# DLRM forward pass: embedding gather, pairwise dot products, MLP, top layer

A Trainium2 kernel in raw Bass, and a series of changes to it. Each change is traced through the code, then its result is given.

The kernel works through 2048 samples as 32 units of 64, four units to a round, in eight rounds. GPSIMD gathers embedding rows by indirect DMA into `emb`, and for the units in `BY_HAND` the sync queue fetches the last chunk row by row into `by_hand`. PE transposes the rows into two `rowsT_ps` banks, the vector and scalar engines copy even and odd field pairs into `embT`, and PE forms the pairwise products in `gram_ps`, which the same two engines copy into `gram`. PE also runs three MLP layers and the top layer through `mlp_ps`, whose results go through `out_sb` to the output. The vector engine zeroes `w_tri`, the sync queue loads the triangle rows of `wt` into it and copies them to `w_gram`, and semaphores order all engines and DMAs.

## The inputs

The reference program's inputs, by name, type and shape:

~~~text
r_dense_features: float32 [2048, 13]
r_sparse_features: int32 [2048, 26]
L0_rec_tables: float32 [26, 12500, 64]
L0_rec_W0: float32 [13, 512]
L0_rec_b0: float32 [512]
L0_rec_W1: float32 [512, 256]
L0_rec_b1: float32 [256]
L0_rec_W2: float32 [256, 64]
L0_rec_b2: float32 [64]
L0_rec_Wt: float32 [389, 256]
L0_rec_bt: float32 [256]
~~~

## The kernel

This version passes the check below.

~~~python
import concourse.bass as bass
from concourse import mybir
from contextlib import ExitStack
def bass_dlrm_forward(
    nc: bass.Bass,
    dense: bass.AP,
    sparse: bass.AP,
    tables: bass.AP,
    w0: bass.AP,
    b0: bass.AP,
    w1: bass.AP,
    b1: bass.AP,
    w2: bass.AP,
    b2: bass.AP,
    wt: bass.AP,
    bt: bass.AP,
    out: bass.AP,
):
    fp32 = mybir.dt.float32
    i32 = mybir.dt.int32
    u32 = mybir.dt.uint32
    ALU = mybir.AluOpType
    ACT = mybir.ActivationFunctionType
    P = 128
    B, ND = dense.shape
    F = sparse.shape[1]
    VOCAB, EMB = tables.shape[1], tables.shape[2]
    H0, H1, H2 = w0.shape[1], w1.shape[1], w2.shape[1]
    NO = wt.shape[1]
    US = 64
    NU = B // US
    NP = NU // 2
    UR = 4
    ROUNDS = NU // UR
    RS = UR * US
    NK = F // 2
    FP = 32
    SQ = P // FP
    NG = US // SQ
    HG = NG // 2
    NS = F // SQ + 1
    CHUNKS = [range(0, 8), range(8, 12), range(12, NK)]
    LAST = len(CHUNKS) - 1
    BANK = [0, 1, 0]
    BY_HAND = [4, 7, 10, 14, 17, 20, 23, 27, 30]
    LOADED = 32
    ROW = EMB * 4
    def col(t, g):
        return SQ * t + g - 2
    def first_slot(g):
        return 0 if col(0, g) > 0 else 1
    sparse_v = sparse.rearrange("(h s t) f -> s h t f", h=2, t=NP)
    out_v = out.rearrange("(m t) o -> m t o", t=NP)
    dense_v = dense.rearrange("(m t) d -> m t d", t=NP)
    tables_v = tables.rearrange("f v e -> (f v) e")
    tables_bytes = tables.rearrange("f v e -> (f v e)").bitcast(mybir.dt.uint8)
    ctx = ExitStack()
    with ctx:
        def sb(name, shape, dt=fp32):
            return ctx.enter_context(nc.sbuf_tensor(name, shape, dt))
        def pb(name, shape, dt=fp32):
            return ctx.enter_context(nc.psum_tensor(name, shape, dt))
        def sem(name):
            return ctx.enter_context(nc.semaphore(name))
        ident = sb("ident", [P, P])
        raw_idx = sb("raw_idx", [P, 2, NP, F], i32)
        wrap = sb("wrap", [P, NU, NK])
        capped = sb("capped", [P, NU, NK])
        wrapped = sb("wrapped", [P, NU, NK])
        field_base = sb("field_base", [P, 1, NK], i32)
        by_hand = sb("by_hand", [P, len(BY_HAND), EMB])
        hand_raw = sb("hand_raw", [NU, US, 2], i32)
        hand_wrap = sb("hand_wrap", [NU, US, 2])
        hand_capped = sb("hand_capped", [NU, US, 2])
        hand_wrapped = sb("hand_wrapped", [NU, US, 2])
        hand_row = sb("hand_row", [NU, US, 2])
        hand_off = sb("hand_off", [NU, 2 * US], u32)
        row_idx = sb("row_idx", [P, NU, NK], u32)
        emb = sb("emb", [P, UR, NK, EMB])
        embT = sb("embT", [P, 2, US, FP])
        gram = sb("gram", [P, 2, NS, P])
        x_sb = sb("x_sb", [P, NP, ND])
        xT = sb("xT", [ND, NP, P])
        w0_sb = sb("w0_sb", [ND, H0])
        w1_sb = sb("w1_sb", [P, H0 // P, H1])
        w2_sb = sb("w2_sb", [P, H1 // P, H2])
        b0_sb = sb("b0_sb", [P, H0 // P])
        b1_sb = sb("b1_sb", [P, H1 // P])
        b2_sb = sb("b2_sb", [H2, 1])
        wd_sb = sb("wd_sb", [H2 + 1, NO])
        w_tri = sb("w_tri", [FP, F - 1, NO])
        w_gram = sb("w_gram", [P, NS, NO])
        h0 = sb("h0", [P, H0 // P, RS])
        h1 = sb("h1", [P, H1 // P, RS])
        h2 = sb("h2", [H2 + 1, RS])
        out_sb = sb("out_sb", [P, 2, NO])
        rowsT_ps = [pb(f"rowsT_ps_{i}", [P, 4, 2, US]) for i in range(2)]
        gram_ps = pb("gram_ps", [P, NG, P])
        mlp_ps = [pb(f"mlp_ps{i}", [P, 512]) for i in range(2)]
        zeros_set = sem("zeros_set")
        ident_ready = sem("ident_ready")
        base_ready = sem("base_ready")
        idx_in = [sem("idx_in_first"), sem("idx_in_rest")]
        idx_step = sem("idx_step")
        idx_ready = sem("idx_ready")
        later_ready = sem("later_ready")
        hand_idx_in = sem("hand_idx_in")
        hand_idx_step = sem("hand_idx_step")
        hand_idx_ready = sem("hand_idx_ready")
        by_hand_in = [sem(f"by_hand_in_{i}") for i in range(len(BY_HAND))]
        tri_zeroed = sem("tri_zeroed")
        consts_set = sem("consts_set")
        x_in = sem("x_in")
        xT_in_psum = sem("xT_in_psum")
        xT_ready = sem("xT_ready")
        mlp_w_in = sem("mlp_w_in")
        tri_in = sem("tri_in")
        w_top_in = sem("w_top_in")
        rows_in = [[sem(f"rows_in_{j}_{c}") for c in range(len(CHUNKS))] for j in range(UR)]
        rowsT_in_psum = [sem(f"rowsT_in_psum_{c}") for c in range(len(CHUNKS))]
        embT_even = [sem(f"embT_even_{c}") for c in range(len(CHUNKS))]
        embT_odd = [sem(f"embT_odd_{c}") for c in range(len(CHUNKS))]
        gram_in_psum = sem("gram_in_psum")
        gram_evac_dve = sem("gram_evac_dve")
        gram_evac_act = sem("gram_evac_act")
        l0_in_psum = sem("l0_in_psum")
        l1_in_psum = sem("l1_in_psum")
        l2_in_psum = sem("l2_in_psum")
        h0_ready = sem("h0_ready")
        h1_ready = sem("h1_ready")
        h2_ready = sem("h2_ready")
        top_in_psum = [sem(f"top_in_psum_{q}") for q in range(2)]
        out_ready = [sem(f"out_ready_{q}") for q in range(2)]
        stored = [sem(f"stored_{q}") for q in range(2)]
        PARTS = [(0, UR), (UR, NU)]
        def tri_row(i):
            return H2 + i * (F - 1) - i * (i - 1) // 2
        def rowsT_evac(copy, c, odd, j):
            ks = CHUNKS[c]
            m = len(ks[odd::2])
            dst = embT[0:EMB, j % 2, :, 0:F].rearrange("p s (k x) -> p k x s", x=2)
            return copy(dst[:, ks.start + odd:ks.stop:2],
                        rowsT_ps[BANK[c]][odd * EMB:(odd + 1) * EMB, 0:m])
        BLOCKS = [(s, g) for s in range(SQ) for g in range(SQ)]
        DVE_BLOCKS, ACT_BLOCKS = BLOCKS[:8], BLOCKS[8:]
        def gram_evac(copy, blocks, j, half):
            q, c0, a0, a1 = j // 2, (j % 2) * US, half * HG, (half + 1) * HG
            for s, g in blocks:
                t0 = first_slot(g)
                src = s * (F - 1) + col(t0, g) - 1
                last = copy(
                    gram[FP * g:FP * (g + 1), q, t0:NS, c0 + a0 * SQ + s:c0 + a1 * SQ:SQ],
                    gram_ps[FP * s:FP * (s + 1), a0:a1, src:src + SQ * (NS - t0 - 1) + 1:SQ].rearrange("p a t -> p t a"))
            return last
        def wait_if_any(eng, semaphore, count):
            if not isinstance(count, int) or count > 0:
                eng.wait_ge(semaphore, count)
        block = ctx.enter_context(nc.Block())
        @block.sync
        def _(sp):
            sp.dma_start(raw_idx[0:US, :, 0:UR // 2, :], sparse_v[:, :, 0:UR // 2, :]).then_inc(idx_in[0], 16)
            for x in range(2):
                sp.dma_start(raw_idx[x * US:(x + 1) * US, :, UR // 2:NP, :], sparse_v[:, :, UR // 2:NP, :]).then_inc(
                    idx_in[1], 16)
            for h in range(2):
                sp.dma_start(hand_raw[h * NP:(h + 1) * NP, :, :], sparse_v[:, h, :, F - 2:F].rearrange(
                    "s t x -> t s x")).then_inc(hand_idx_in, 16)
            sp.dma_start(w1_sb[:, :, :], w1.rearrange("(c p) n -> p c n", p=P)).then_inc(mlp_w_in, 16)
            sp.dma_start(w2_sb[:, :, :], w2.rearrange("(c p) n -> p c n", p=P)).then_inc(mlp_w_in, 16)
            sp.dma_start(wd_sb[0:H2, :], wt[0:H2, :]).then_inc(w_top_in, 16)
            sp.dma_start(wd_sb[H2:H2 + 1, :], bt.rearrange("(a n) -> a n", a=1)).then_inc(w_top_in, 16)
            sp.wait_ge(tri_zeroed, 1)
            for i in range(F - 1):
                n = F - 1 - i
                sp.dma_start(w_tri[i:i + 1, i:F - 1, :],
                             wt[tri_row(i):tri_row(i) + n, :].rearrange("(a j) n -> a j n", a=1)).then_inc(tri_in, 16)
            def fetch_rows(i, first, stop):
                n = BY_HAND[i]
                at = n % 2 * NP + n // 2
                for c0 in range(first, stop, LOADED):
                    _, offs = nc.values_load_multi_w_load_instructions(
                        hand_off[at:at + 1, c0:c0 + LOADED], engines=[sp.engine], min_val=0,
                        max_val=(F * VOCAB - 1) * ROW,
                        skip_runtime_bounds_check_because="DVE has clamped the rows to their tables")
                    for c, off in enumerate(offs, c0):
                        row = c % 2 * US + c // 2
                        sp.dma_start(by_hand[row:row + 1, i, :].bitcast(mybir.dt.uint8),
                                     tables_bytes[bass.ds(off, ROW)].rearrange("(a e) -> a e", a=1)
                                     ).then_inc(by_hand_in[i], 16)
            sp.wait_ge(hand_idx_ready, 1)
            fetch_rows(0, 0, 64)
            sp.wait_ge(tri_in, 16 * (F - 1))
            for g in range(SQ):
                t0 = first_slot(g)
                sp.dma_start(w_gram[FP * g:FP * (g + 1), t0:NS, :],
                             w_tri[:, col(t0, g) - 1:F - 1:SQ, :]).then_inc(w_top_in, 16)
            fetch_rows(0, 64, P)
            for i in range(1, len(BY_HAND)):
                fetch_rows(i, 0, P)
            for q in range(2):
                sp.wait_ge(stored[q], 16 * ROUNDS)
        @block.gpsimd
        def _(pool):
            for x in range(2):
                nc.gpsimd.iota(field_base[x * US:(x + 1) * US, 0, :], pattern=[[2 * VOCAB, NK]],
                               base=x * VOCAB, channel_multiplier=0).then_inc(base_ready, 1)
            pool.wait_ge(base_ready, 2)
            pool.wait_ge(zeros_set, 1)
            nc.gpsimd.affine_select(out=ident[:, :], in_=ident[:, :], pattern=[[-1, P]], base=0,
                                    channel_multiplier=1, compare_op=ALU.not_equal, fill=1.0).then_inc(ident_ready, 1)
            def gather(r, j):
                wait_if_any(pool, rowsT_in_psum[LAST], r * UR + j + 1 - UR)
                if r == 1 and j == 0:
                    pool.wait_ge(later_ready, 1)
                nc.gpsimd.nop(nofuse=True)
                for c, ks in enumerate(CHUNKS):
                    if c == LAST and r * UR + j in BY_HAND:
                        continue
                    for k in ks:
                        nc.gpsimd.indirect_dma_start(
                            emb[:, j, k, :], None, tables_v[:, :],
                            bass.IndirectOffsetOnAxis(ap=row_idx[:, r * UR + j, k:k + 1], axis=0),
                        ).then_inc(rows_in[j][c], 16)
            pool.wait_ge(idx_ready, 1)
            for r in range(ROUNDS):
                for j in range(UR):
                    gather(r, j)
        @block.vector
        def _(dve):
            nc.vector.memset(ident[:, :], 0.0).then_inc(zeros_set, 1)
            nc.vector.memset(w_gram[:, 0, :], 0.0)
            steps = [0]
            for part, (u0, u1) in enumerate(PARTS):
                if part == 1:
                    nc.vector.memset(w_tri[:, :, :], 0.0).then_inc(tri_zeroed, 1)
                dve.wait_ge(idx_in[part], 32)
                halves = [(slice(x * US, (x + 1) * US),
                           raw_idx[x * US:(x + 1) * US, :, u0 // 2:u1 // 2, x:F:2].rearrange("s h t k -> s t h k"))
                          for x in range(2)]
                def by_unit(buf, rows):
                    return buf[rows, u0:u1, :].rearrange("s (t h) k -> s t h k", h=2)
                for rows, raw in halves:
                    nc.vector.tensor_scalar(by_unit(wrap, rows), raw, 0.0, float(VOCAB), ALU.is_lt, ALU.mult)
                    last = nc.vector.tensor_scalar(by_unit(capped, rows), raw, float(VOCAB - 1), None, ALU.min)
                last.then_inc(idx_step, 1)
                dve.wait_ge(idx_step, 2 * part + 1)
                nc.vector.tensor_tensor(wrapped[:, u0:u1, :], capped[:, u0:u1, :], wrap[:, u0:u1, :],
                                        ALU.add).then_inc(idx_step, 1)
                dve.wait_ge(idx_step, 2 * part + 2)
                if part == 0:
                    dve.wait_ge(base_ready, 2)
                dst = row_idx[:, u0:u1, :]
                nc.vector.scalar_tensor_tensor(
                    out=dst, in0=wrapped[:, u0:u1, :], scalar=0.0,
                    in1=field_base[:, :, :].to_broadcast([P, u1 - u0, NK]), op0=ALU.max,
                    op1=ALU.add).then_inc(idx_ready if part == 0 else later_ready, 1)
            dve.wait_ge(hand_idx_in, 32)
            nc.vector.tensor_scalar(hand_wrap[:, :, :], hand_raw[:, :, :], 0.0, float(VOCAB), ALU.is_lt, ALU.mult)
            nc.vector.tensor_scalar(hand_capped[:, :, :], hand_raw[:, :, :], float(VOCAB - 1), None,
                                    ALU.min).then_inc(hand_idx_step, 1)
            dve.wait_ge(hand_idx_step, 1)
            nc.vector.tensor_tensor(hand_wrapped[:, :, :], hand_capped[:, :, :], hand_wrap[:, :, :],
                                    ALU.add).then_inc(hand_idx_step, 1)
            dve.wait_ge(hand_idx_step, 2)
            for x in range(2):
                last = nc.vector.tensor_scalar(hand_row[:, :, x], hand_wrapped[:, :, x], 0.0,
                                               float((F - 2 + x) * VOCAB), ALU.max, ALU.add)
            last.then_inc(hand_idx_step, 1)
            dve.wait_ge(hand_idx_step, 3)
            nc.vector.tensor_scalar(hand_off[:, :], hand_row[:, :, :].rearrange("n s x -> n (s x)"), float(ROW),
                                    None, ALU.mult).then_inc(hand_idx_ready, 1)
            nc.vector.memset(embT[:, :, :, :], 0.0)
            nc.vector.memset(gram[:, :, 0, :], 0.0)
            nc.vector.memset(h2[H2:H2 + 1, :], 1.0).then_inc(consts_set, 1)
            dve.wait_ge(consts_set, 1)
            def embT_evac(r, j):
                n = r * UR + j
                wait_if_any(dve, gram_in_psum, (n - 1) * 2)
                for c in range(len(CHUNKS)):
                    dve.wait_ge(rowsT_in_psum[c], n + 1)
                    rowsT_evac(nc.vector.tensor_copy, c, 0, j).then_inc(embT_even[c], 1)
            def gram_blocks(r, j):
                if j % 2 == 0:
                    wait_if_any(dve, top_in_psum[j // 2], r)
                for half in range(2):
                    dve.wait_ge(gram_in_psum, (r * UR + j) * 2 + half + 1)
                    gram_evac(nc.vector.tensor_copy, DVE_BLOCKS, j, half).then_inc(gram_evac_dve, 1)
            def out_evac(r, q):
                dve.wait_ge(top_in_psum[q], r + 1)
                wait_if_any(dve, stored[q], r * 16)
                nc.vector.tensor_copy(out_sb[:, q, :], mlp_ps[q][:, 0:NO]).then_inc(out_ready[q], 1)
            def vector_round(r, first=False):
                for j in range(UR):
                    embT_evac(r, j)
                    if j == 0 and not first:
                        out_evac(r - 1, 1)
                    if j == 3:
                        out_evac(r, 0)
                    gram_blocks(r, j)
            vector_round(0, first=True)
            for r in range(1, ROUNDS):
                vector_round(r)
            out_evac(ROUNDS - 1, 1)
        @block.scalar
        def _(act):
            act.dma_start(raw_idx[US:P, :, 0:UR // 2, :], sparse_v[:, :, 0:UR // 2, :]).then_inc(idx_in[0], 16)
            act.dma_start(x_sb[:, :, :], dense_v).then_inc(x_in, 16)
            act.dma_start(w0_sb[:, :], w0).then_inc(mlp_w_in, 16)
            with nc.allow_non_contiguous_dma(reason="bias columns"):
                act.dma_start(b0_sb[:, :], b0.rearrange("(c p) -> p c", p=P)).then_inc(mlp_w_in, 16)
                act.dma_start(b1_sb[:, :], b1.rearrange("(c p) -> p c", p=P)).then_inc(mlp_w_in, 16)
                act.dma_start(b2_sb[:, :], b2.rearrange("(p c) -> p c", c=1)).then_inc(mlp_w_in, 16)
            for i in range(4):
                act.wait_ge(xT_in_psum, i + 1)
                nc.scalar.copy(xT[:, 4 * i:4 * i + 4, :], rowsT_ps[i % 2][0:ND, :, :, :]).then_inc(xT_ready, 1)
            act.wait_ge(consts_set, 1)
            act.wait_ge(mlp_w_in, 96)
            def embT_evac(r, j):
                n = r * UR + j
                wait_if_any(act, gram_in_psum, (n - 1) * 2)
                for c in range(len(CHUNKS)):
                    if len(CHUNKS[c]) > 1:
                        act.wait_ge(rowsT_in_psum[c], n + 1)
                        rowsT_evac(nc.scalar.copy, c, 1, j).then_inc(embT_odd[c], 1)
            def gram_blocks(r, j):
                if j % 2 == 0:
                    wait_if_any(act, top_in_psum[j // 2], r)
                for half in range(2):
                    act.wait_ge(gram_in_psum, (r * UR + j) * 2 + half + 1)
                    gram_evac(nc.scalar.copy, ACT_BLOCKS, j, half).then_inc(gram_evac_act, 1)
            def l0_evac(r):
                for half in range(2):
                    act.wait_ge(l0_in_psum, r * 2 + half + 1)
                    for m in range(2):
                        c = 2 * half + m
                        last = nc.scalar.activation(h0[:, c, :], mlp_ps[half][:, m * RS:(m + 1) * RS], ACT.Relu,
                                                    bias=b0_sb[:, c:c + 1])
                last.then_inc(h0_ready, 1)
            def l1_evac(r):
                act.wait_ge(l1_in_psum, r + 1)
                for m in range(2):
                    last = nc.scalar.activation(h1[:, m, :], mlp_ps[0][:, m * RS:(m + 1) * RS], ACT.Relu,
                                                bias=b1_sb[:, m:m + 1])
                last.then_inc(h1_ready, 1)
            def l2_evac(r):
                act.wait_ge(l2_in_psum, r + 1)
                nc.scalar.activation(h2[0:H2, :], mlp_ps[1][0:H2, 0:RS], ACT.Relu,
                                     bias=b2_sb[:, 0:1]).then_inc(h2_ready, 1)
            def store(r, q):
                act.wait_ge(out_ready[q], r + 1)
                act.dma_start(out_v[:, bass.ds(r * 2 + q, 1), :], out_sb[:, q:q + 1, :]).then_inc(stored[q], 16)
            def scalar_round(r, first=False):
                embT_evac(r, 0)
                if not first:
                    store(r - 1, 0)
                gram_blocks(r, 0)
                embT_evac(r, 1)
                if not first:
                    store(r - 1, 1)
                l0_evac(r)
                gram_blocks(r, 1)
                l1_evac(r)
                embT_evac(r, 2)
                l2_evac(r)
                gram_blocks(r, 2)
                embT_evac(r, 3)
                gram_blocks(r, 3)
            scalar_round(0, first=True)
            for r in range(1, ROUNDS):
                scalar_round(r)
            store(ROUNDS - 1, 0)
            store(ROUNDS - 1, 1)
        @block.tensor
        def _(pe):
            pe.wait_ge(ident_ready, 1)
            pe.wait_ge(x_in, 16)
            for t in range(NP):
                i, u = t // 4, t % 4
                if u == 0 and i >= 2:
                    pe.wait_ge(xT_ready, i - 1)
                last = nc.tensor.transpose(rowsT_ps[i % 2][0:ND, u, :, :], x_sb[:, t, :], ident[:, :])
                if u == 3:
                    last.then_inc(xT_in_psum, 1)
            pe.wait_ge(xT_ready, 4)
            pe.wait_ge(mlp_w_in, 96)
            pe.wait_ge(consts_set, 1)
            def mlp_l0(r):
                for half in range(2):
                    wait_if_any(pe, out_ready[half], r)
                    nc.tensor.nop(nofuse=True)
                    for m in range(2):
                        c = 2 * half + m
                        last = nc.tensor.matmul(mlp_ps[half][:, m * RS:(m + 1) * RS], w0_sb[:, c * P:(c + 1) * P],
                                                xT[:, bass.ds(r * 2, 2), :], start=True, stop=True)
                    last.then_inc(l0_in_psum, 1)
            def mlp_l1(r):
                pe.wait_ge(h0_ready, r + 1)
                for m in range(2):
                    for c in range(H0 // P):
                        last = nc.tensor.matmul(mlp_ps[0][:, m * RS:(m + 1) * RS], w1_sb[:, c, m * P:(m + 1) * P],
                                                h0[:, c, :], start=(c == 0), stop=(c == H0 // P - 1))
                last.then_inc(l1_in_psum, 1)
            def mlp_l2(r):
                pe.wait_ge(h1_ready, r + 1)
                for c in range(H1 // P):
                    last = nc.tensor.matmul(mlp_ps[1][0:H2, 0:RS], w2_sb[:, c, :], h1[:, c, :],
                                            start=(c == 0), stop=(c == H1 // P - 1))
                last.then_inc(l2_in_psum, 1)
            def transposes(r, j, chunks=range(len(CHUNKS))):
                n = r * UR + j
                for c in chunks:
                    ks = CHUNKS[c]
                    own = c == LAST and n in BY_HAND
                    if own:
                        pe.wait_ge(by_hand_in[BY_HAND.index(n)], 16 * P)
                    else:
                        earlier = sum(m in BY_HAND for m in range(j, n, UR)) if c == LAST else 0
                        pe.wait_ge(rows_in[j][c], (r + 1 - earlier) * (16 * len(ks)))
                    if c == LAST:
                        pe.wait_ge(embT_even[0], n + 1)
                        pe.wait_ge(embT_odd[0], n + 1)
                    else:
                        wait_if_any(pe, embT_even[c], n)
                        wait_if_any(pe, embT_odd[c], n)
                        if c == 0:
                            wait_if_any(pe, embT_even[LAST], n)
                    if len(ks) == 1:
                        nc.tensor.nop(nofuse=True)
                    for k in ks[::2]:
                        m = min(2, ks.stop - k)
                        last = nc.tensor.transpose(rowsT_ps[BANK[c]][0:m * EMB, (k - ks.start) // 2, :, :],
                                                   by_hand[:, BY_HAND.index(n), :] if own else emb[:, j, k:k + m, :],
                                                   ident[:, :])
                    last.then_inc(rowsT_in_psum[c], 1)
            def gram_products(r, j):
                n = r * UR + j
                pe.wait_ge(embT_even[LAST], n + 1)
                pe.wait_ge(embT_odd[LAST - 1], n + 1)
                for half in range(2):
                    wait_if_any(pe, gram_evac_dve, (n - 1) * 2 + half + 1)
                    wait_if_any(pe, gram_evac_act, (n - 1) * 2 + half + 1)
                    for a in range(half * HG, (half + 1) * HG):
                        samples = embT[:, j % 2, a * SQ:(a + 1) * SQ, :]
                        last = nc.tensor.matmul(gram_ps[:, a, 0:SQ * (F - 1)], samples.rearrange("p s f -> p (s f)"),
                                                samples[:, :, 1:F], start=True, stop=True)
                    last.then_inc(gram_in_psum, 1)
            def top(r, q, slots=range(NS)):
                if slots.start == 0:
                    pe.wait_ge(h2_ready, r + 1)
                    nc.tensor.matmul(mlp_ps[q][:, 0:NO], h2[:, q * P:(q + 1) * P], wd_sb[:, :],
                                     start=True, stop=False)
                    pe.wait_ge(gram_evac_dve, (r * UR + 2 * q + 2) * 2)
                    pe.wait_ge(gram_evac_act, (r * UR + 2 * q + 2) * 2)
                for t in slots:
                    last = nc.tensor.matmul(mlp_ps[q][:, 0:NO], gram[:, q, t, :], w_gram[:, t, :],
                                            start=False, stop=(t == NS - 1))
                if slots.stop == NS:
                    last.then_inc(top_in_psum[q], 1)
            def tensor_round(r, first=False):
                transposes(r, 0)
                if not first:
                    top(r - 1, 1)
                gram_products(r, 0)
                transposes(r, 1)
                mlp_l0(r)
                gram_products(r, 1)
                mlp_l1(r)
                transposes(r, 2)
                mlp_l2(r)
                gram_products(r, 2)
                if first:
                    pe.wait_ge(w_top_in, 96)
                    pe.wait_ge(tri_zeroed, 1)
                if r == ROUNDS - 1:
                    top(r, 0)
                    transposes(r, 3)
                else:
                    transposes(r, 3, range(1))
                    top(r, 0, range(0, 3))
                    transposes(r, 3, range(1, 2))
                    top(r, 0, range(3, NS))
                    transposes(r, 3, range(2, 3))
                gram_products(r, 3)
            tensor_round(0, first=True)
            for r in range(1, ROUNDS):
                tensor_round(r)
            top(ROUNDS - 1, 1)
_INS = ['r_dense_features', 'r_sparse_features', 'L0_rec_tables', 'L0_rec_W0', 'L0_rec_b0', 'L0_rec_W1',
        'L0_rec_b1', 'L0_rec_W2', 'L0_rec_b2', 'L0_rec_Wt', 'L0_rec_bt']
_OUTS = [((2048, 256), 'float32')]
def kernel(**inputs):
    import numpy as _np
    import concourse.bacc as _bacc
    from concourse import mybir as _mybir
    from concourse.bass_utils import run_bass_kernel_spmd as _run
    nc = _bacc.Bacc("TRN2", target_bir_lowering=False, num_devices=1)
    arrays, args = {}, []
    for name in _INS:
        a = _np.ascontiguousarray(inputs[name])
        arrays[f"in_{name}_dram"] = a
        args.append(nc.dram_tensor(f"in_{name}_dram", a.shape, _mybir.dt.from_np(a.dtype), kind="ExternalInput").ap())
    for i, (shape, dtype) in enumerate(_OUTS):
        dt = _mybir.dt.from_np(_np.dtype(dtype))
        args.append(nc.dram_tensor(f"out_{i}_dram", shape, dt, kind="ExternalOutput").ap())
    bass_dlrm_forward(nc, *args)
    r = _run(nc, [arrays], core_ids=[0])
    got = tuple(r.results[0][f"out_{i}_dram"] for i in range(len(_OUTS)))
    return got[0]
~~~

## The check

Each version is built for the chip and then run in the instruction-level simulator with its race detector on. The run must end, and the outputs must be finite and agree with the reference within bounds. A version can fail by a data race (a PSUM bank conflict among them), a semaphore race, a deadlock, NaN or inf, wrong values, a read of memory that it has not written, or a refusal by the build. The simulator fills memory that was never written with NaN and refuses most reads of bytes that still belong to an earlier tile.

## Change 1, to the kernel above

~~~diff
--- before.py
+++ after.py
@@ -169,11 +169,6 @@
             sp.dma_start(w2_sb[:, :, :], w2.rearrange("(c p) n -> p c n", p=P)).then_inc(mlp_w_in, 16)
             sp.dma_start(wd_sb[0:H2, :], wt[0:H2, :]).then_inc(w_top_in, 16)
             sp.dma_start(wd_sb[H2:H2 + 1, :], bt.rearrange("(a n) -> a n", a=1)).then_inc(w_top_in, 16)
-            sp.wait_ge(tri_zeroed, 1)
-            for i in range(F - 1):
-                n = F - 1 - i
-                sp.dma_start(w_tri[i:i + 1, i:F - 1, :],
-                             wt[tri_row(i):tri_row(i) + n, :].rearrange("(a j) n -> a j n", a=1)).then_inc(tri_in, 16)
             def fetch_rows(i, first, stop):
                 n = BY_HAND[i]
                 at = n % 2 * NP + n // 2
@@ -189,6 +184,11 @@
                                      ).then_inc(by_hand_in[i], 16)
             sp.wait_ge(hand_idx_ready, 1)
             fetch_rows(0, 0, 64)
+            sp.wait_ge(tri_zeroed, 1)
+            for i in range(F - 1):
+                n = F - 1 - i
+                sp.dma_start(w_tri[i:i + 1, i:F - 1, :],
+                             wt[tri_row(i):tri_row(i) + n, :].rearrange("(a j) n -> a j n", a=1)).then_inc(tri_in, 16)
             sp.wait_ge(tri_in, 16 * (F - 1))
             for g in range(SQ):
                 t0 = first_slot(g)
@@ -272,6 +272,7 @@
             nc.vector.memset(embT[:, :, :, :], 0.0)
             nc.vector.memset(gram[:, :, 0, :], 0.0)
             nc.vector.memset(h2[H2:H2 + 1, :], 1.0).then_inc(consts_set, 1)
+            nc.vector.memset(w_tri[:, :, :], 0.0).then_inc(tri_zeroed, 1)
             dve.wait_ge(consts_set, 1)
             def embT_evac(r, j):
                 n = r * UR + j
~~~

The change moves the `w_tri` row loads on the sync queue behind `fetch_rows(0, 0, 64)` and adds another zeroing memset of `w_tri`, also incrementing `tri_zeroed`, after the `consts_set` memset. Two things are to be checked: whether every `w_tri` load is ordered after the last memset of `w_tri`, and whether PE's `wait_ge(tri_zeroed, 1)` still covers the memset of `w_gram[:, 0, :]`.

`w_tri` is now zeroed twice on the vector queue, each time with `.then_inc(tri_zeroed, 1)`: in the `part == 1` branch, and again behind the `h2` memset. The sync queue waits for `hand_idx_ready`, raised by the instruction that writes `hand_off`, issues `fetch_rows(0, 0, 64)`, and then meets `sp.wait_ge(tri_zeroed, 1)`. The first memset alone brings that semaphore to 1. Behind `hand_off` the vector queue still holds four memsets: `embT`, `gram`, `h2` and, last, `w_tri`. So both waits of the sync queue can be met while the fourth memset has not started. The `F - 1` row loads and that memset write the same rows of `w_tri`, and a count of 1 does not separate them.

`nc.vector.memset(w_gram[:, 0, :], 0.0)` is the second instruction on the vector queue, ahead of both memsets of `w_tri`. The Trainium skill (PSUM page) calls that queue strict FIFO, so PE's wait for 1 still covers it. The break is at the row loads, whose data the late memset can turn back to zero.

Verdict: it fails with a data race.

Result: the version failed with a data race.

~~~text
RaceCondition: Single-core race (core 0)
WRITE(w_tri) without proper synchronization with prior op WRITE(w_tri) which is DVE instruction #25, but this WRITE is only synchronized with DVE instructions through #21. The current op is SDMA packets on HWDGE queue of SP (qSPDynamicHW) engines 0 (#73 on engine 0).
Prior Instruction I-4916 : DVE Memset out=[dt.float32@w_tri_set:[[6400, 32], [1, 6400]]] mode=Const constant=0  update:S[tri_zeroed]++1
Current Instruction I-257 :  SP DMACopy wait:S[tri_zeroed]>=1 out=[dt.float32@w_tri_set:[[6400, 1], [1, 6400]]] in=[dt.float32@in_L0_rec_Wt_dram_set+16384:[[6400, 1], [1, 6400]]] queue=qSPDynamicHW mode=Copy oob_is_err=True cce_op=AluOpType.bypass single_packet=False ant_dge_precooked=True  update:S[tri_in]+=16
~~~

## Change 2, to the kernel above

~~~diff
--- before.py
+++ after.py
@@ -45,6 +45,7 @@
     BY_HAND = [4, 7, 10, 14, 17, 20, 23, 27, 30]
     LOADED = 32
     ROW = EMB * 4
+    SPARE = [5, 4]
     def col(t, g):
         return SQ * t + g - 2
     def first_slot(g):
@@ -169,11 +170,6 @@
             sp.dma_start(w2_sb[:, :, :], w2.rearrange("(c p) n -> p c n", p=P)).then_inc(mlp_w_in, 16)
             sp.dma_start(wd_sb[0:H2, :], wt[0:H2, :]).then_inc(w_top_in, 16)
             sp.dma_start(wd_sb[H2:H2 + 1, :], bt.rearrange("(a n) -> a n", a=1)).then_inc(w_top_in, 16)
-            sp.wait_ge(tri_zeroed, 1)
-            for i in range(F - 1):
-                n = F - 1 - i
-                sp.dma_start(w_tri[i:i + 1, i:F - 1, :],
-                             wt[tri_row(i):tri_row(i) + n, :].rearrange("(a j) n -> a j n", a=1)).then_inc(tri_in, 16)
             def fetch_rows(i, first, stop):
                 n = BY_HAND[i]
                 at = n % 2 * NP + n // 2
@@ -189,6 +185,11 @@
                                      ).then_inc(by_hand_in[i], 16)
             sp.wait_ge(hand_idx_ready, 1)
             fetch_rows(0, 0, 64)
+            sp.wait_ge(tri_zeroed, 1)
+            for i in range(F - 1):
+                n = F - 1 - i
+                sp.dma_start(w_tri[i:i + 1, i:F - 1, :],
+                             wt[tri_row(i):tri_row(i) + n, :].rearrange("(a j) n -> a j n", a=1)).then_inc(tri_in, 16)
             sp.wait_ge(tri_in, 16 * (F - 1))
             for g in range(SQ):
                 t0 = first_slot(g)
@@ -231,8 +232,6 @@
             nc.vector.memset(w_gram[:, 0, :], 0.0)
             steps = [0]
             for part, (u0, u1) in enumerate(PARTS):
-                if part == 1:
-                    nc.vector.memset(w_tri[:, :, :], 0.0).then_inc(tri_zeroed, 1)
                 dve.wait_ge(idx_in[part], 32)
                 halves = [(slice(x * US, (x + 1) * US),
                            raw_idx[x * US:(x + 1) * US, :, u0 // 2:u1 // 2, x:F:2].rearrange("s h t k -> s t h k"))
@@ -272,6 +271,7 @@
             nc.vector.memset(embT[:, :, :, :], 0.0)
             nc.vector.memset(gram[:, :, 0, :], 0.0)
             nc.vector.memset(h2[H2:H2 + 1, :], 1.0).then_inc(consts_set, 1)
+            nc.vector.memset(w_tri[:, :, :], 0.0).then_inc(tri_zeroed, 1)
             dve.wait_ge(consts_set, 1)
             def embT_evac(r, j):
                 n = r * UR + j
@@ -291,10 +291,12 @@
                 nc.vector.tensor_copy(out_sb[:, q, :], mlp_ps[q][:, 0:NO]).then_inc(out_ready[q], 1)
             def vector_round(r, first=False):
                 for j in range(UR):
+                    if r == ROUNDS - 1 and j == 3:
+                        out_evac(r, 0)
                     embT_evac(r, j)
                     if j == 0 and not first:
                         out_evac(r - 1, 1)
-                    if j == 3:
+                    if r < ROUNDS - 1 and j == 3:
                         out_evac(r, 0)
                     gram_blocks(r, j)
             vector_round(0, first=True)
@@ -444,6 +446,10 @@
                         last = nc.tensor.matmul(gram_ps[:, a, 0:SQ * (F - 1)], samples.rearrange("p s f -> p (s f)"),
                                                 samples[:, :, 1:F], start=True, stop=True)
                     last.then_inc(gram_in_psum, 1)
+            def spare(n):
+                pe.wait_ge(out_ready[0], ROUNDS)
+                for _ in range(n):
+                    nc.tensor.matmul(mlp_ps[0][:, 0:NO], ident[:, :], w_gram[:, 0, :], start=True, stop=True)
             def top(r, q, slots=range(NS)):
                 if slots.start == 0:
                     pe.wait_ge(h2_ready, r + 1)
@@ -473,7 +479,9 @@
                     pe.wait_ge(tri_zeroed, 1)
                 if r == ROUNDS - 1:
                     top(r, 0)
-                    transposes(r, 3)
+                    transposes(r, 3, range(1))
+                    spare(SPARE[0])
+                    transposes(r, 3, range(1, len(CHUNKS)))
                 else:
                     transposes(r, 3, range(1))
                     top(r, 0, range(0, 3))
@@ -484,6 +492,7 @@
             tensor_round(0, first=True)
             for r in range(1, ROUNDS):
                 tensor_round(r)
+            spare(SPARE[1])
             top(ROUNDS - 1, 1)
 _INS = ['r_dense_features', 'r_sparse_features', 'L0_rec_tables', 'L0_rec_W0', 'L0_rec_b0', 'L0_rec_W1',
         'L0_rec_b1', 'L0_rec_W2', 'L0_rec_b2', 'L0_rec_Wt', 'L0_rec_bt']
~~~

The change moves the `w_tri` memset and row loads later, evacuates the last round's first output before `embT_evac`, and adds `spare` matmuls into `mlp_ps[0]`. Two things are to be checked: whether `spare` writes `mlp_ps[0]` only after its last reader has finished, and whether the earlier `out_evac(r, 0)` waits on nothing that PE reaches only after `spare`.

`spare` begins with `pe.wait_ge(out_ready[0], ROUNDS)`, a wait for 8. Each round calls `out_evac(r, 0)` exactly once, so the eighth increment comes from round 7's copy out of `mlp_ps[0]`. The scalar engine's last read of that bank is in `l1_evac(7)`, whose `h1_ready` PE awaits in `mlp_l2(7)`, ahead of `spare`. After that `top(7, 1)` uses `mlp_ps[1]`. The 5 and 4 spare matmuls therefore write a bank whose readers have all finished.

The earlier `out_evac(7, 0)` waits for `top_in_psum[0]` at 8 and `stored[0]` at 112. PE raises the former in `top(r, 0)`, which stands before `transposes(r, 3, range(1))` and `spare`; its own waits for 60 gram evacuations are met by `gram_blocks(7, 1)`. The seventh store, `store(6, 0)`, is issued early in `scalar_round(7)`. Neither wait depends on `spare`, so no circle forms.

`w_tri` keeps a single memset, now behind `consts_set`'s, and a single set of row loads behind `sp.wait_ge(tri_zeroed, 1)`, so one increment meets a wait for one.

Verdict: it passes the check.

Result: the version passed the check.

## Change 3, to the kernel above

~~~diff
--- before.py
+++ after.py
@@ -269,9 +269,10 @@
             dve.wait_ge(hand_idx_step, 3)
             nc.vector.tensor_scalar(hand_off[:, :], hand_row[:, :, :].rearrange("n s x -> n (s x)"), float(ROW),
                                     None, ALU.mult).then_inc(hand_idx_ready, 1)
-            nc.vector.memset(embT[:, :, :, :], 0.0)
+            nc.vector.memset(embT[:, :, :, F:FP], 0.0)
             nc.vector.memset(gram[:, :, 0, :], 0.0)
             nc.vector.memset(h2[H2:H2 + 1, :], 1.0).then_inc(consts_set, 1)
+            nc.vector.memset(w_tri[:, :, :], 0.0).then_inc(tri_zeroed, 1)
             dve.wait_ge(consts_set, 1)
             def embT_evac(r, j):
                 n = r * UR + j
~~~

The change narrows the `embT` memset to columns `F:FP` and adds another memset of `w_tri` that increments `tri_zeroed`. Two things are to be checked: whether every `embT` element that `gram_products` reads, on all `P` partitions, has been written beforehand, and whether every `w_tri` row load is ordered after the last memset of `w_tri`.

`rowsT_evac` writes `embT[0:EMB, j % 2, :, 0:F]`. Its source slice `odd * EMB:(odd + 1) * EMB` must fit the 128 partitions of `rowsT_ps`, so `EMB` is at most 64. The narrowed memset writes columns `F:FP` on all 128 partitions. Partitions from `EMB` to 127, at least 64 of them, thus have columns 0 to `F - 1` written by neither. `gram_products` takes `samples = embT[:, j % 2, a * SQ:(a + 1) * SQ, :]`, all 128 partitions and all columns, as one operand and `samples[:, :, 1:F]` as the other. The first matmul of `gram_products(0, 0)` reads those unwritten elements. On a chip, whatever SBUF held there would be summed into every product.

`sp.wait_ge(tri_zeroed, 1)` is met by the `w_tri` memset of the `part == 1` branch, whereas the added memset raises the count to 2. The row loads are not ordered after it, which is a second fault. That one concerns two writes; the matmul, by contrast, asks for data that does not exist, and the run likely stops there.

Verdict: it reads memory that it has not written, or goes out of bounds.

Result: the version read memory that it had not written, or went out of bounds.

~~~text
RuntimeError: Attempt to read data for sbuf tensor embT (id: 21) accessed memory that's partially uninitialized
~~~
